# A change to a kernel

A Trainium2 kernel in Tile. Each change is traced through the code before it is run; then its result is given, and at the end why.

## The inputs

From the reference program:

~~~python
kernel_name = 'mk_metaformer_d2_conv_nhwc96_c05b38'
~~~

The reference program's inputs, by name, type and shape:

~~~text
x: float32 [8, 128, 128, 96]
L0_conv_w1: float32 [192, 96]
L0_conv_soa1_scale: float32 [1]
L0_conv_soa1_bias: float32 [1]
L0_conv_cw0: float32 [16, 9, 192, 2]
L0_conv_cw1: float32 [8, 4, 192, 2]
L0_conv_cw2: float32 [24, 13, 192, 2]
L0_conv_sp_w: float32 [48, 96]
L0_conv_bn_gamma: float32 [48]
L0_conv_bn_beta: float32 [48]
L0_conv_bn_mean: float32 [48]
L0_conv_bn_var: float32 [48]
L0_conv_fc1: float32 [36, 144]
L0_conv_mlp_scale: float32 [1]
L0_conv_mlp_bias: float32 [1]
L0_conv_fc2: float32 [576, 36]
L0_conv_w2: float32 [96, 192]
L0_ffn_W1: float32 [384, 96]
L0_ffn_b1: float32 [384]
L0_ffn_W2: float32 [96, 384]
L0_ffn_b2: float32 [96]
L1_conv_w1: float32 [192, 96]
L1_conv_soa1_scale: float32 [1]
L1_conv_soa1_bias: float32 [1]
L1_conv_cw0: float32 [16, 9, 192, 2]
L1_conv_cw1: float32 [8, 4, 192, 2]
L1_conv_cw2: float32 [24, 13, 192, 2]
L1_conv_sp_w: float32 [48, 96]
L1_conv_bn_gamma: float32 [48]
L1_conv_bn_beta: float32 [48]
L1_conv_bn_mean: float32 [48]
L1_conv_bn_var: float32 [48]
L1_conv_fc1: float32 [36, 144]
L1_conv_mlp_scale: float32 [1]
L1_conv_mlp_bias: float32 [1]
L1_conv_fc2: float32 [576, 36]
L1_conv_w2: float32 [96, 192]
L1_ffn_W1: float32 [384, 96]
L1_ffn_b1: float32 [384]
L1_ffn_W2: float32 [96, 384]
L1_ffn_b2: float32 [96]
~~~

## The kernel

This version passes the check below. Parts that the changes do not touch are left out, as marked.

~~~python
from contextlib import ExitStack
import numpy as np
import concourse.bass as bass
import concourse.tile as tile
from concourse import mybir
from concourse._compat import with_exitstack
from concourse.masks import make_identity
F32 = mybir.dt.float32
F16 = mybir.dt.float16
F8 = mybir.dt.float8e5
AF = mybir.ActivationFunctionType
ALU = mybir.AluOpType
AX = mybir.AxisListType
PSUM = bass.MemoryType.PSUM
DRAM = bass.MemoryType.DRAM
B, H, W, C = 8, 128, 128, 96
M = 2 * C
NS = 3
SC = 48
RHID = 36
HID = 4 * C
NKW = W // 2 + 1
HH = H // 2
SCALES = ((16, 9), (8, 4), (24, 13))
NHS = sum(h for h, _ in SCALES)
NWS = sum(w for _, w in SCALES)
NG = 2 * NHS
GP = 112
RG = 8
RH = RG // 2
NRG = H // RG
KC = 4
NKC = NKW // KC
PACK = NKC // 2
GK = 68
UM = 48
UN = 8
NU = NG // UN
NA, NY = 3, 3
LAG = 3
UAHEAD, UPAUSE, UEND = 3, 18, 36
EVENTS_AFTER = ("P", 9)
WE = M + SC
NORM_ACT, NORM_ACT_TAIL = (4, 5, 6, 7), (1, 3, 4, 5, 6, 7)
CAST_ACT, CAST_ACT_TAIL = (0, 1, 2), (0,)
SD_POOL_RAMP = ((0, 1),)
TICK = (
    ("P", 0, 3), ("F", 7, 1), ("S", 6, 0), ("P", 3, 1), ("S", 22, -2), ("S", 2, 1),
    ("S", 23, -2), ("P", 1, 2), ("F", 8, 1), ("S", 3, 1), ("S", 7, 0), ("F", 12, 0),
    ("F", 13, 0), ("S", 8, 0), ("S", 16, -1), ("P", 4, 1), ("P", 12, -1), ("P", 13, -1),
    ("F", 0, 2), ("S", 17, -1), ("F", 14, 0), ("N", 0, 0), ("P", 5, 0), ("S", 9, 0),
    ("F", 9, 1), ("N", 1, 0), ("S", 18, -1), ("F", 15, 0), ("P", 14, -1), ("S", 19, -1),
    ("F", 10, 1), ("S", 0, 3), ("P", 15, -1), ("N", 2, 0), ("P", 16, -1), ("S", 10, 0),
    ("F", 16, 0), ("P", 6, 0), ("S", 11, 0), ("P", 17, -1), ("P", 7, 0), ("S", 12, 0),
    ("S", 4, 1), ("F", 11, 1), ("P", 18, -1), ("P", 8, 0), ("P", 19, -1), ("P", 2, 2),
    ("F", 17, 0), ("P", 20, -1), ("S", 20, -1), ("S", 5, 1), ("F", 18, 0), ("S", 13, 0),
    ("F", 1, 2), ("P", 9, 0), ("S", 21, -1), ("P", 10, 0), ("S", 1, 2), ("F", 2, 2),
    ("F", 3, 2), ("P", 11, 0), ("S", 14, 0), ("S", 15, 0), ("F", 4, 2), ("F", 5, 2),
    ("F", 6, 2),
)
GATE = {
    1: ((19, 0), (30, 1), (41, 2), (50, 3), (55, 4), (58, 5), (63, 6)),
    2: ((3, 7), (19, 8), (27, 9), (35, 10)),
}
RISE = (
    ("F", 7, 1), ("P", 1, 2), ("P", 0, 3), ("P", 13, -1), ("U", 0, 0), ("F", 12, 0),
    ("P", 3, 1), ("P", 5, 0), ("N", 0, 0), ("U", 1, 0), ("P", 4, 1), ("F", 13, 0),
    ("U", 2, 0), ("P", 14, -1), ("P", 6, 0), ("P", 15, -1), ("F", 8, 1), ("P", 16, -1),
    ("P", 17, -1), ("F", 14, 0), ("P", 7, 0), ("P", 18, -1), ("F", 9, 1), ("P", 8, 0),
    ("F", 10, 1), ("P", 19, -1), ("P", 20, -1), ("N", 1, 0), ("F", 15, 0), ("F", 11, 1),
    ("P", 9, 0), ("F", 0, 3), ("P", 10, 0), ("P", 11, 0), ("F", 16, 0), ("F", 1, 2),
    ("F", 2, 2), ("N", 2, 0), ("F", 3, 2), ("F", 17, 0), ("P", 12, 0), ("P", 2, 2),
    ("F", 4, 2), ("F", 5, 2), ("F", 18, 0), ("F", 6, 2),
)
RISE_GATE = {
    1: ((8, 0), (25, 1), (29, 2), (37, 3), (38, 4), (42, 5), (45, 6)),
    2: ((7, 7), (24, 8), (30, 9), (32, 10)),
}
FALL = (
    ("S", 14, -1), ("F", 0, 2), ("S", 6, 0), ("F", 17, -1), ("S", 1, 1), ("S", 19, -2),
    ("S", 0, 2), ("F", 7, 1), ("S", 7, 0), ("F", 18, -1), ("F", 8, 1), ("S", 23, -3),
    ("S", 2, 1), ("S", 15, -1), ("F", 12, 0), ("S", 3, 1), ("N", 0, 0), ("S", 20, -2),
    ("S", 16, -1), ("S", 8, 0), ("S", 21, -2), ("S", 9, 0), ("S", 17, -1), ("S", 10, 0),
    ("S", 18, -1), ("F", 1, 2), ("N", 1, 0), ("F", 9, 1), ("S", 11, 0), ("S", 12, 0),
    ("F", 13, 0), ("F", 10, 1), ("S", 13, 0), ("N", 2, 0), ("F", 14, 0), ("S", 4, 1),
    ("F", 2, 2), ("F", 15, 0), ("S", 5, 1), ("F", 3, 2), ("F", 4, 2), ("F", 16, 0),
    ("S", 22, -2), ("F", 11, 1), ("F", 5, 2), ("F", 6, 2),
)
RAMP = (
    ("U", 0, 0), ("P", 0, 4), ("P", 13, 0), ("U", 1, 0), ("P", 20, -1), ("P", 7, 1),
    ("P", 1, 4), ("U", 2, 0), ("P", 3, 2), ("P", 4, 2), ("P", 8, 1), ("N", 1, -1),
    ("P", 14, 0), ("N", 0, 0), ("N", 2, -1), ("P", 2, 3), ("P", 9, 1), ("P", 10, 1),
    ("P", 15, 0), ("P", 11, 1), ("P", 16, 0), ("P", 17, 0), ("P", 18, 0), ("P", 19, 0),
    ("P", 5, 2), ("P", 12, 1), ("P", 6, 2),
)
TAIL = (
    ("N", 1, -1), ("S", 14, -2), ("S", 20, -3), ("S", 15, -2), ("S", 8, -1), ("S", 21, -3),
    ("S", 0, 2), ("S", 9, -1), ("S", 16, -2), ("S", 17, -2), ("N", 2, -1), ("S", 10, -1),
    ("S", 4, 0), ("S", 5, 0), ("S", 18, -2), ("S", 22, -3), ("S", 1, 1), ("S", 2, 1),
    ("S", 19, -2), ("S", 3, 1), ("S", 11, -1), ("N", 0, 0), ("S", 12, -1), ("S", 6, 0),
    ("S", 7, 0), ("S", 23, -3), ("S", 13, -1),
)
RAMP_BANKS = {
    "pa0": 0, "pa1": 1, "pw0": 2, "pw1": 2, "pt_a": 1, "ps_u": 0, "ps_v0": 3, "ps_v1": 4,
}
BANKS = {
    "ps_g": 4, "ph": 3, "pl": 4, "pa0": 1, "pa1": 0, "pw0": 0, "pw1": 0, "pt_a": 0,
    "pf0": 1, "pf1": 0, "py0": 2, "py1": 2, "pz0": 3, "pz1": 4, "pi0": 3, "pi1": 4,
    "ps_r0": 3, "ps_r1": 4, "pt_c": 1, "pm0": 2, "pm1": 2, "pm2": 0, "po": 1, "px": 3,
    "pg": 3,
}
RISE_BANKS = {
    "ps_g": 3, "ph": 3, "pl": 3, "pa0": 2, "pa1": 0, "pw0": 0, "pw1": 2, "pt_a": 2,
    "pf0": 0, "pf1": 2, "py0": 1, "py1": 1, "pz0": 3, "pz1": 4, "pi0": 3, "pi1": 4,
    "px": 3, "pg": 3, "ps_u": 0, "ps_v0": 3, "ps_v1": 4,
}
FALL_BANKS = {
    "pf0": 0, "pf1": 2, "py0": 1, "py1": 1, "pz0": 3, "pz1": 4, "pi0": 3, "pi1": 4,
    "ps_r0": 3, "ps_r1": 4, "pt_c": 0, "pm0": 1, "pm1": 2, "pm2": 0, "po": 2, "px": 4,
}
TAIL_BANKS = {
    "ps_r0": 3, "ps_r1": 4, "pt_c": 0, "pm0": 0, "pm1": 2, "pm2": 2, "po": 1,
}
LAYER_INS = (
    "conv_w1", "conv_soa1_scale", "conv_soa1_bias", "cw", "conv_sp_w", "conv_bn_gamma",
    "conv_bn_beta", "conv_bn_mean", "conv_bn_var", "conv_fc1", "conv_mlp_scale",
    "conv_mlp_bias", "conv_fc2", "conv_w2", "ffn_W1", "ffn_b1", "ffn_W2", "ffn_b2",
)
def _cubic(t, a=-0.75):
    t = abs(t)
    if t <= 1.0:
        return (a + 2) * t**3 - (a + 3) * t**2 + 1.0
    if t < 2.0:
        return a * t**3 - 5 * a * t**2 + 8 * a * t - 4 * a
    return 0.0
def _resize_mat(old, new):
    m = np.zeros((new, old), np.float32)
    for j in range(new):
        s = j * (old - 1) / (new - 1)
        f = int(np.floor(s))
        for k in range(-1, 3):
            m[j, min(max(f + k, 0), old - 1)] += _cubic(s - (f + k))
    return m
def _constants():
    n = np.arange(128)
# ... lines 146 to 157 left out
    for p in range(2):
        c, s = cos[:HH, p:HH:2].copy(), -sin[:HH, p:HH:2]
        two = np.full((1, HH // 2), 2.0)
        if p == 0:
# ... lines 162 to 185 left out
    for i in range(M // UM):
        rw4[32 * i : 32 * i + NWS] = rw
    made = dict(
        dft=f_w, fwd=np.stack(fwd, 1), inv=np.stack(inv, 1), idft=d, rh=rh2, rw=rw4,
        fwd0=fwd0, inv0=inv0, rh0=rh0.reshape(GP, 128),
    )
    return {k: np.ascontiguousarray(v, dtype=np.float32) for k, v in made.items()}
def _bc(ap, n):
    p, a = ap.shape
    return ap.unsqueeze(2).to_broadcast([p, a, n])
def _bc_mid(ap, n):
    p, a = ap.shape
    return ap.unsqueeze(1).to_broadcast([p, n, a])
@with_exitstack
def metaformer_kernel(ctx: ExitStack, tc: tile.TileContext, x, cst, layers, out):
    nc = tc.nc
    mm = nc.tensor.matmul
    dram = ctx.enter_context(tc.tile_pool(name="dram", bufs=1, space=DRAM))
    const = ctx.enter_context(tc.tile_pool(name="const", bufs=1))
    pp = ctx.enter_context(tc.tile_pool(name="psum", bufs=1, space=PSUM))
    banks = dict(BANKS, ps_w=3)
    on_act, on_pool = {}, {}
    def bank2(name):
        return pp.tile([128, 2, 512], F32, name=name, tag=f"d{banks[name]}")
    def bank1(name):
        return pp.tile([128, 512], F32, name=name, tag=f"s{banks[name]}")
    nc.scalar.preload_act_table_set("natural_log_exp_and_others")
    ident = const.tile([128, 128], F32, name="ident")
    make_identity(nc, ident)
    ident8 = const.tile([128, 128], F8, name="ident8")
    nc.vector.tensor_copy(ident8, ident, saturate=False)
    kt = {}
    def constants(*names):
        for k in names:
            kt[k] = const.tile(list(cst[k].shape), F32, name=f"k_{k}")
            nc.sync.dma_start(kt[k], cst[k])
    ones = const.tile([128, 1], F32, name="ones")
    nc.vector.memset(ones, 1.0)
    mid = [dram.tile([W, H, C], F32, name=f"mid{b}") for b in range(B)]
    u_d = [dram.tile([NKW, GP, M], F32, name=f"u_d{l}") for l in range(len(layers))]
    a_d = [dram.tile([128, HH, 2, M], F32, name=f"a_d{i}") for i in range(NA)]
    y_d = [dram.tile([128, HH, 2, C], F32, name=f"y_d{i}") for i in range(NY)]
    def load_filters(l, p):
        cws[l] = us.tile([128, UM, NG], F32, name="cw")
        for i in range(M // UM):
            nc.sync.dma_start(cws[l][32 * i : 32 * i + NWS], p["cw"][:, i * UM : (i + 1) * UM, :])
    def filters(i):
        l, n0 = i // NU, i % NU * UN
        pu = bank2("ps_u")
        pss = [pu[:NKW, i, : UN * UM] for i in range(2)]
        pss += [bank1(f"ps_v{i}")[:NKW, : UN * UM] for i in range(2)]
        for i in range(M // UM):
            mm(
                pss[i].rearrange("p (n m) -> p n m", m=UM),
                kt["rw"][32 * i : 32 * i + NWS],
                cws[l][32 * i : 32 * i + NWS, :, n0 : n0 + UN].rearrange("p m n -> p n m"),
                start=True,
                stop=True,
            )
        yield
        u = us.tile([NKW, UN, M], F32, name="u", bufs=3)
        uv = u.rearrange("p n (i m) -> p i n m", m=UM)
        for i, ps in enumerate(pss):
            o = ps.rearrange("p (n m) -> p n m", m=UM)
            if i < 2:
                nc.scalar.copy(uv[:, i], o)
            else:
                nc.vector.tensor_copy(uv[:, i], o)
# ... lines 254 to 258 left out
    def padding(l):
        dst = u_d[l][:, NHS:64, :].rearrange("k (a n) m -> k a (n m)", n=4)
        nc.sync.dma_start(dst, _bc_mid(pad, 4))
    K1 = C + 1
    temps = [{}, {}]
    def load(l, name, shape, view):
        temps[l][name] = us.tile(shape, F32, name=name)
        nc.sync.dma_start(temps[l][name], view)
        return temps[l][name]
    def kept(l, name, shape, dtype=F32):
        wts[l][name] = const.tile(shape, dtype, name=f"{name}_{l}")
        return wts[l][name]
    def row(v, n):
        return v.partition_broadcast(n)
    def projection_weights(l, p):
        bva = load(l, "bva", [K1, SC], row(p["conv_bn_var"], K1))
# ... lines 275 to 277 left out
        raw = us.tile([C, WE], F32, name="raw")
# ... lines 279 to 287 left out
        bns = us.tile([K1, SC], F32, name="bns")
        t0 = us.tile([K1, SC], F32, name="bn_t0")
# ... lines 290 to 298 left out
        cen = us.tile([C, C], F32, name="cen")
# ... lines 300 to 312 left out
    def other_weights(l, p):
        wt = wts[l]
        fc1g = load(l, "fc1g", [C, RHID], p["conv_fc1"][:C, :])
        fc1s = us.tile([2 * SC, RHID], F32, name="fc1s")
# ... lines 317 to 376 left out
    xTs = [const.tile([C + 1, RG, 128], F32, name=f"xT{i}") for i in range(2)]
    for t in xTs:
        nc.vector.memset(t[C:], 1.0)
    rwT = const.tile([C, 2, 128], F32, name="rwT")
    nc.vector.memset(rwT, 0.0)
    eps = const.tile([128, 2, RG], F32, name="eps")
    for i, e in enumerate((1e-6, 1e-5)):
        nc.vector.memset(eps[:, i], e)
    ab = ctx.enter_context(tc.tile_pool(name="ab", bufs=2))
    early = ExitStack()
    us = early.enter_context(tc.tile_pool(name="us", bufs=1))
    pad = us.tile([NKW, 4 * M], F32, name="pad")
    nc.gpsimd.memset(pad, 0.0)
    def rows(ap, g, s):
        v = ap.rearrange("(a w) (s h) c -> w a s h c", a=2, s=2)
        return v[:, :, s, g * RH : (g + 1) * RH, :]
    def pixel_rows(ap, g, p, a):
        v = ap.rearrange("(a w) (s h) c -> w a s (h c)", a=2, s=2)
        h = g * RH + 2 * p
        return v[:, a, :, h * C : (h + 2) * C]
    class Norms:
        def __init__(self):
            self.st, self.slots = None, []
        def stats(self, slot, xt):
            if self.st is None:
                self.st = ab.tile([128, 2, RG, 6], F32, name="st")
            for j in range(RG):
                nc.vector.bn_stats(self.st[:, slot, j, :], xt[:, j, :])
            self.slots.append(slot)
            return self
        def steps(self):
            if not self.slots:
                yield from [None] * 3
                return
            sl = slice(min(self.slots), max(self.slots) + 1)
            def new(name):
                return ab.tile([128, 2, RG], F32, name=f"n_{name}")
# ... lines 414 to 417 left out
            sm = ab.tile([128, 2, RG, 2], F32, name="n_sm")
# ... lines 419 to 437 left out
        def __init__(self, l, b):
            self.l, self.b, self.wt = l, b, wts[l]
            self.n = l * B + b
            self.src = x[b] if l == 0 else mid[b]
            self.dst = out[b] if l == len(layers) - 1 else mid[b]
            self.a, self.y = a_d[self.n % NA], y_d[self.n % NY]
    def pixels(jb, g):
        wt = jb.wt
        xt = ab.tile([128, 2, 2, 2 * C], F32, name="xt", bufs=3)
        for p in range(2):
            for a in range(2):
                nc.sync.dma_start(xt[64 * p : 64 * p + 64, a], pixel_rows(jb.src, g, p, a))
        yield
        if g == 0:
            jb.gs = ab.tile([C, NRG], F32, name="gs")
            jb.acc = ab.tile([128, 4, SC], F32, name="acc")
        xt = xt.rearrange("p a s (j c) -> p (a s j) c", c=C)
        nm = norms[-1].stats(0, xt)
        yield
        rs = nm.rs[:, 0]
        xn = ab.tile([128, RG, C], F32, name="xn_a")
        nc.gpsimd.tensor_tensor(xn, xt, _bc(rs, C), ALU.mult)
        yield
        pt = bank2("pt_a").rearrange("p a (r t) -> p (a r) t", t=128)[:C]
        for j in range(RG):
            nc.tensor.transpose(pt[:, j, :], xn[:, j, :], ident)
        yield
        xT = xTs[g % 2]
        nc.scalar.activation(xT[:C], pt, AF.Copy, accum_out=jb.gs[:, g : g + 1])
        yield
        sds = []
        for j in range(2):
            pw = bank2(f"pw{j}")[:, :, : 2 * WE]
            for a in range(2):
                for i in range(2):
                    o = pw[:, a, i * WE : (i + 1) * WE]
                    mm(o, xT[:, 4 * a + 2 * i + j, :], wt["w1"], start=True, stop=True)
            yield
            r = ab.tile([128, 2, 2, WE], F32, name="r")
            nc.scalar.activation(r.rearrange("p a s c -> p a (s c)"), pw, AF.Relu)
            yield
            xs = ab.tile([128, 2, 2, M], F32, name="xs")
            nc.scalar.activation(xs, r[:, :, :, :M], AF.Square)
            yield
            rc = r[:, :, :, M:].rearrange("p a s c -> p (a s) c")
            if g == 0 and j == 0:
                nc.gpsimd.tensor_copy(jb.acc, rc)
            else:
                nc.gpsimd.tensor_tensor(jb.acc, jb.acc, rc, ALU.add)
            yield
            sd = ab.tile([128, 2, 2, M], F32, name="sd")
            for e, op in enumerate((ALU.add, ALU.subtract)):
                on = nc.gpsimd if (j, e) in on_pool["sd"] else nc.vector
                on.tensor_tensor(sd[:, e], xs[:, 0], xs[:, 1], op)
            sds.append(sd)
            yield
        pas = []
        for j, sd in enumerate(sds):
            pa = bank2(f"pa{j}")[:, :, : 2 * M]
            for p in range(2):
                for e in range(2):
                    mm(
                        pa[64 * e : 64 * e + 64, p].rearrange("q (s m) -> q s m", m=M),
                        wt["dft"][64 * p : 64 * p + 64, 64 * e : 64 * e + 64],
                        sd[64 * p : 64 * p + 64, e],
                        start=True,
                        stop=True,
                    )
            pas.append(pa.rearrange("q p (s m) -> q p s m", m=M))
            yield
        at = ab.tile([128, RH, 2, M], F32, name="at")
        av = at.rearrange("q (p j) e m -> q p j e m", j=2)
        for j, pa in enumerate(pas):
            lo = ab.tile([128, 2, M], F32, name="lo")
            nc.scalar.copy(lo, pa[:, :, 1, :])
            yield
            nc.vector.tensor_tensor(av[:, :, j, 0, :], pa[:, :, 0, :], lo, ALU.add)
            nc.vector.tensor_tensor(av[:, :, j, 1, :], pa[:, :, 0, :], lo, ALU.subtract)
            if j == 0:
                yield
        nc.sync.dma_start(jb.a[:, g * RH : (g + 1) * RH], at)
        yield
    def gate(jb):
        wt = jb.wt
        gsum = ab.tile([C, 1], F32, name="gsum", bufs=1)
        nc.vector.tensor_reduce(gsum, jb.gs, AX.X, ALU.add)
        sacc = ab.tile([128, 2, SC], F32, name="sacc", bufs=1)
        nc.vector.tensor_tensor(sacc, jb.acc[:, :2], jb.acc[:, 2:], ALU.add)
        yield
        ps = bank1("ps_g")[: 2 * SC, 0:1]
        mm(ps, sacc.rearrange("p r s -> p (r s)"), ones, start=True, stop=True)
        yield
        ssum = ab.tile([2 * SC, 1], F32, name="ssum", bufs=1)
        nc.vector.tensor_copy(ssum, ps)
        yield
        ph = bank1("ph")[:GK, 0:1]
        mm(ph, wt["fc1g"], gsum, start=True, stop=False)
        mm(ph, wt["fc1s"], ssum, start=False, stop=True)
        yield
        hr = ab.tile([GK, 1], F32, name="hr", bufs=1)
        hm = ab.tile([GK, 1], F32, name="hm", bufs=1)
# ... lines 539 to 542 left out
        pl = bank1("pl")[:C, : 2 * NS]
        for u in range(2):
            for s in range(NS):
                at = s * M + u * C
                mm(
                    pl[:, u * NS + s : u * NS + s + 1], wt["fc2"][:, at : at + C], hm,
                    start=True, stop=True,
                )
        yield
        lv = pl.rearrange("p (u s) -> p u s", s=NS)
        mx = ab.tile([C, 2], F32, name="mx", bufs=1)
        lg = ab.tile([C, 2, NS], F32, name="lg", bufs=1)
# ... lines 555 to 562 left out
        h0 = 0
        for s, (h, _) in enumerate(SCALES):
            to = rwT.rearrange("p u (r h) -> p u r h", r=2)[:, :, :, h0 : h0 + h]
            r, d = (
# ... lines 567 to 570 left out
        yield
        pg = bank1("pg")[:GP, :M]
        for u in range(2):
            nc.tensor.transpose(pg[:, u * C : (u + 1) * C], rwT[:, u, :GP], ident[:C, :C])
        yield
        rw = ab.tile([GP, M], F32, name="rw")
        nc.scalar.copy(rw, pg)
        jb.rw = rw
        yield
    def chunk(k):
        p0, c = (64, k) if k < PACK else (0, k - PACK)
        return k * KC, p0 + c * KC
    def frequencies(jb, k):
        wt = jb.wt
        k0, re = chunk(k)
        im, packed = re + 32, k == PACK
        n = KC + packed
        al = ab.tile([128, 2, KC, M], F32, name="al")
        ut = ab.tile([GP, KC + 1, M], F32, name="ut")
        av = jb.a.rearrange("k h e m -> h e k m")
        for p, first in enumerate((re, im)):
            for e in range(2):
                nc.sync.dma_start(al[64 * p : 64 * p + 64, e], av[:, e, first : first + KC])
        ud = u_d[jb.l].rearrange("k n m -> n k m")
        nc.sync.dma_start(ut[:, 1:], ud[:, k0 : k0 + KC])
        if packed:
            nc.sync.dma_start(ut[:, :1], ud[:, NKW - 1 :])
        yield
        nc.gpsimd.tensor_tensor(ut[:, -n:], ut[:, -n:], _bc_mid(jb.rw, n), ALU.mult)
        if packed:
            nc.vector.tensor_scalar(al[:HH, 0, 0, :], al[:HH, 0, 0, :], wt["dc"], None, ALU.add)
        yield
        alf = al.rearrange("p e k m -> p e (k m)")
        utf = ut.rearrange("p k m -> p (k m)")
        def filter_mm(j):
            pf = bank2(f"pf{j // 2}")
            for t in range(1 if packed and j == 0 else 0, 3):
                c0 = (j + 1) * M + 128 * t
                for i in range(2):
                    mm(
                        pf[:, i, t * 128 : (t + 1) * 128],
                        utf[64 * i : 64 * i + NHS, c0 : c0 + 128],
                        kt["rh"][64 * i : 64 * i + NHS, :],
                        start=True,
                        stop=True,
                    )
            return pf
        def filter_mm_packed():
            px = bank1("px").rearrange("p (t f) -> p t f", t=2)
            for t in range(2):
                pv = px[:, t, :256].rearrange("p (i b k) -> p i b k", b=2, k=HH // 2)
                for b in range(2):
                    c0 = (1 - b) * M + 128 * t
                    mm(
                        pv[:, :, b, :], utf[:, c0 : c0 + 128],
                        kt["rh0"].rearrange("p (i k) -> p i k", k=HH // 2),
                        start=True, stop=True,
                    )
            return px
        def fft_mm(j):
            py = bank2(f"py{j // 2}").rearrange("p a (b e k) -> p (a b) e k", e=2, k=128)
            pack = packed and j == 0
            for t in (0, 2, 1) if pack else range(3):
                c0 = j * M + 128 * t
                for e in range(2):
# ... lines 636 to 638 left out
                        parts = [(0, 64, f0), (64, 128, fe)]
                    for p0, p1, f in parts:
                        mm(py[p0:p1, t, e, :], alf[:, e, c0 + p0 : c0 + p1], f, start=True, stop=True)
            return py.rearrange("p t e (r k) -> p (t e) r k", k=HH)[:, :6]
        def filter_out(pf, px=None):
            cf = ab.tile([128, 2, 3, 128], F32, name="cf")
            pv = pf[:, :, : 3 * 128].rearrange("p r (t f) -> p r t f", f=128)
            if px is None:
                nc.scalar.copy(cf, pv)
                return cf
            xv = px[:, :, :256].rearrange("p t (r f) -> p r t f", f=128)
            nc.scalar.copy(cf[:, :, 0, :], xv[:, :, 0])
            nc.scalar.copy(cf[:64, :, 1, :], xv[:64, :, 1])
            nc.scalar.copy(cf[64:, :, 1, :], pv[64:, :, 1, :])
            nc.scalar.copy(cf[:, :, 2, :], pv[:, :, 2, :])
            return cf
        def products(yv, cf, pack):
            pr = ab.tile([128, 2, 6, 2, HH], F32, name="pr")
            cr, ci = (
                cf[:, i].rearrange("p t f -> p (t f)").rearrange("p (t k) -> p t k", k=HH)
                for i in range(2)
            )
            p0, p1 = pr[:, 0], pr[:, 1]
            crb = cr.unsqueeze(2).to_broadcast([128, 6, 2, HH])
            nc.vector.tensor_tensor(p0, yv, crb, ALU.mult)
            nc.vector.scalar_tensor_tensor(
                p1[:, :, 0, :], yv[:, :, 1, :], -1.0, ci, ALU.mult, ALU.mult
            )
            nc.vector.tensor_tensor(p1[:, :, 1, :], yv[:, :, 0, :], ci, ALU.mult)
            if pack:
                for q, te in ((slice(0, 64), slice(0, 3, 2)), (slice(64, 128), slice(0, 1))):
                    nc.vector.tensor_tensor(
                        p0[q, te, 1, :: HH // 2], yv[q, te, 1, :: HH // 2],
                        ci[q, te, :: HH // 2], ALU.mult,
                    )
            return pr
        def filtered(pr, pack):
            if pack:
                for q, te in ((slice(0, 64), slice(0, 3, 2)), (slice(64, 128), slice(0, 1))):
                    nc.gpsimd.memset(pr[q, 1, te, :, :: HH // 2], 0.0)
            xf = ab.tile([128, 3, 2, 128], F32, name="xf", bufs=3)
            nc.gpsimd.tensor_tensor(
                xf.rearrange("p t e f -> p (t e) f"),
                pr[:, 0].rearrange("p t r k -> p t (r k)"),
                pr[:, 1].rearrange("p t r k -> p t (r k)"),
                ALU.add,
            )
            return xf
        pf0 = filter_mm(0)
        yield
        pf1 = filter_mm(2)
        yield
        px = filter_mm_packed() if packed else None
        yield
        py0 = fft_mm(0)
        yield
        cf0 = filter_out(pf0, px)
        yield
        cf1 = filter_out(pf1)
        yield
        pr0 = products(py0, cf0, packed)
        yield
        xfs = [filtered(pr0, packed)]
        yield
        py1 = fft_mm(2)
        yield
        pr1 = products(py1, cf1, False)
        yield
        xfs.append(filtered(pr1, False))
        yield
        pz = [
            bank1(f"pz{t}")[:, : 4 * C].rearrange("p (j e c) -> p j e c", j=2, e=2)
            for t in range(2)
        ]
        for j, xf in enumerate(xfs):
            for e in range(2):
                for t in range(2):
# ... lines 716 to 729 left out
        zt = ab.tile([128, 2, KC * C], F32, name="zt")
# ... lines 731 to 742 left out
        yo = ab.tile([128, KC * C], F32, name="yo")
        nc.scalar.copy(yo, pi[0][:, : KC * C])
        yield
        yt = ab.tile([128, KC, 2, C], F32, name="yt")
        for s, op in enumerate((ALU.add, ALU.subtract)):
            nc.vector.tensor_tensor(
                yt[:, :, s, :],
# ... lines 750 to 752 left out
            )
        yv = jb.y.rearrange("k h s c -> h k (s c)")
        yi = yt.rearrange("p k s c -> p k (s c)")
        for p, first in enumerate((re, im)):
            nc.sync.dma_start(yv[:, first : first + KC], yi[64 * p : 64 * p + 64])
        yield
    pools = []
    def tokens(jb, g):
        wt = jb.wt
        v = pools[0].tile([128, RH, 2, C], F32, name="v", bufs=3)
        nc.sync.dma_start(v, jb.y[:, g * RH : (g + 1) * RH])
        xr = pools[0].tile([128, 2, RH, C], F32, name="xr", bufs=5)
        for s in range(2):
            nc.sync.dma_start(xr[64 * s : 64 * s + 64], rows(jb.src, g, s))
        yield
        pr = [bank1(f"ps_r{p}")[:, : RH * C] for p in range(2)]
        for p in range(2):
            for s in range(2):
                q = slice(64 * p, 64 * p + 64)
                mm(
                    pr[p][64 * s : 64 * s + 64].rearrange("p (h c) -> p h c", c=C),
                    kt["idft"][q],
                    v[q, :, s, :],
                    start=True,
                    stop=True,
                )
        yield
        xv = xr.rearrange("p a h c -> p a (h c)")
        nc.vector.tensor_tensor(xv, _bc_mid(pr[0], 2), xv, ALU.add)
        for a, op in enumerate((ALU.add, ALU.subtract)):
            nc.vector.tensor_tensor(xv[:, a], xv[:, a], pr[1], op)
        yield
# ... lines 785 to 787 left out
        xn = pools[0].tile([128, RG, C], F8, name="xn_c")
        for h in range(2):
            for j in range(RH * h, RH * h + RH):
                if j in on_act["norm"]:
                    nc.scalar.activation(
                        xn[:, j, :], x8[:, j, :], AF.Identity,
                        bias=nm.nb[:, 1, j : j + 1], scale=nm.rs[:, 1, j : j + 1],
                        saturate=False,
                    )
                else:
                    nc.vector.tensor_scalar(
                        xn[:, j, :], x8[:, j, :], nm.rs[:, 1, j : j + 1], nm.nb[:, 1, j : j + 1],
                        ALU.mult, ALU.add, saturate=False,
                    )
            yield
        pt = bank2("pt_c")[:C]
        for j in range(RG):
            o = pt[:, j // 4, (j % 4) * 128 : (j % 4 + 1) * 128]
            mm(o, xn[:, j, :], ident8, start=True, stop=True)
        yield
        xq = pools[0].tile([C, 2, 512], F8, name="xq")
        nc.scalar.activation(xq, pt, AF.Copy, saturate=False)
        yield
        h8 = pools[0].tile([128, 3, 1024], F8, name="h8")
        for k in range(3):
            pm = bank2(f"pm{k}")
            fk = wt["f1_q"][:, k * 128 : (k + 1) * 128]
            for s in range(2):
                mm(pm[:, s, :], fk, xq[:, s, :], start=True, stop=True)
            yield
            y16 = pools[0].tile([128, 2, 512], F16, name="y16", bufs=3)
            nc.scalar.copy(y16, pm)
            yield
            a16 = pools[0].tile([128, 2, 512], F16, name="a16", bufs=3)
            nc.vector.tensor_scalar(a16, y16, wt["b1"][:, k : k + 1], 0.0, ALU.add, ALU.max)
            yield
            hk = h8[:, k, :].rearrange("p (a b) -> p a b", a=2)
            if k in on_act["cast"]:
                nc.scalar.activation(hk, a16, AF.Copy, saturate=False)
            else:
                nc.gpsimd.tensor_copy(hk, a16, saturate=False)
            yield
        po = bank2("po")
        for j in range(RG):
            for k in range(3):
                mm(
                    po[:, j // 4, (j % 4) * C : (j % 4 + 1) * C],
                    h8[:, k, j * 128 : (j + 1) * 128],
                    wt["f2_q"][:, k, :],
# ... lines 837 to 840 left out
        o16 = pools[0].tile([128, RG, C], F16, name="o16")
        ov, pv = o16.rearrange("p (a b) c -> p a (b c)", a=2), po[:, :, : RH * C]
        if on_act["out"]:
            nc.scalar.copy(ov, pv)
        else:
            nc.vector.tensor_copy(ov, pv)
        yield
        nc.vector.tensor_tensor(o16, o16, _bc_mid(wt["b2"], RG), ALU.add)
        yield
        y = pools[0].tile([128, 2, RH, C], F32, name="y")
        nc.gpsimd.tensor_tensor(y.rearrange("p s h c -> p (s h) c"), x8, o16, ALU.add)
        for s in range(2):
            nc.sync.dma_start(rows(jb.dst, g, s), y[64 * s : 64 * s + 64])
        yield
    stages = {"P": pixels, "F": frequencies, "S": tokens}
    offset = {"P": 0, "F": NRG + LAG, "S": 2 * (NRG + LAG)}
    def group(i):
        i -= UAHEAD
        return min(i, NU - 1) if i < UPAUSE else min(i - UPAUSE + NU, 2 * NU - 1)
    jobs = [Job(l, b) for l in range(len(layers)) for b in range(B)]
    first, behind = max(a for _, _, a in RAMP), -min(a for _, _, a in TAIL)
    at, given, norms = {}, {}, []
    on_act.update(norm=NORM_ACT, cast=CAST_ACT, out=True)
    on_pool.update(sd=SD_POOL_RAMP)
    n = NRG * len(jobs)
    def advance(stage, step, last):
        for i in range(given.get((stage, step), 0), last + 1):
            if (stage, i) not in at:
# ... lines 869 to 874 left out
                else:
                    at[stage, i] = stages[stage](jobs[i // NRG], i % NRG)
            next(at[stage, i])
            given[stage, step] = i + 1
    offset["N"], offset["U"] = -first, 0
    with tc.manual_schedule():
# ... lines 881 to 885 left out
        for t in range(-first, n + offset["S"] + behind + 1):
# ... lines 887 to 900 left out
            if t == UEND:
                padding(1)
                early.close()
                pools.append(ctx.enter_context(tc.tile_pool(name="sb", bufs=2)))
# ... lines 905 to 918 left out
def kernel(**inputs):
# ... lines 920 to 923 left out
    def give(name, a):
        a = np.ascontiguousarray(a)
        arrays[f"in_{name}_dram"] = a
        dt = mybir.dt.from_np(a.dtype)
        return nc.dram_tensor(f"in_{name}_dram", a.shape, dt, kind="ExternalInput").ap()
# ... lines 929 to 946 left out
    out = nc.dram_tensor("out_0_dram", (B, W, H, C), F32, kind="ExternalOutput").ap()
# ... lines 948 to 952 left out
~~~

## The check

Each version is built for the chip and then run in the instruction-level simulator with its race detector on. The run must end, and the outputs must be finite and agree with the reference within bounds. A version can fail by a data race, a semaphore race, a deadlock, NaN or inf, wrong values, a read of memory that it has not written, or a refusal by the build. The simulator fills memory that was never written with NaN and refuses most reads of bytes that still belong to an earlier tile. Tile gives a tile its slot at its first write; tiles of one tag take their slots in the order in which the code first writes them, while other ready work may be reordered; a deadlock over slots is found when the kernel is built. The race detector takes semaphore waits and drains, with what follows from them, as order. Queue order serves between TensorE's matmuls and transposes, except in the row-tile case below; on another engine it does not order a compute instruction's write after an earlier compute instruction's read, whatever the distance. It also counts as data races, when nothing orders them, two engines on one PSUM bank and 32-partition quadrant, reads included; two matmuls from different row tiles of one tiling mode into one bank and quadrant; and two Pool instructions in which different Q7 cores both read or both write the same 16 partitions, the cores being counted from each operand's start partition. A wait on an engine's compute instruction covers its earlier compute instructions. Most reads of SBUF or PSUM bytes last written under another tensor's name are refused, padding included.

## Change 1, to the kernel above

~~~diff
--- before.py
+++ after.py
@@ -45,81 +45,86 @@
 CAST_ACT, CAST_ACT_TAIL = (0, 1, 2), (0,)
 SD_POOL_RAMP = ((0, 1),)
 TICK = (
-    ("P", 0, 3), ("F", 7, 1), ("S", 6, 0), ("P", 3, 1), ("S", 22, -2), ("S", 2, 1),
-    ("S", 23, -2), ("P", 1, 2), ("F", 8, 1), ("S", 3, 1), ("S", 7, 0), ("F", 12, 0),
-    ("F", 13, 0), ("S", 8, 0), ("S", 16, -1), ("P", 4, 1), ("P", 12, -1), ("P", 13, -1),
-    ("F", 0, 2), ("S", 17, -1), ("F", 14, 0), ("N", 0, 0), ("P", 5, 0), ("S", 9, 0),
-    ("F", 9, 1), ("N", 1, 0), ("S", 18, -1), ("F", 15, 0), ("P", 14, -1), ("S", 19, -1),
-    ("F", 10, 1), ("S", 0, 3), ("P", 15, -1), ("N", 2, 0), ("P", 16, -1), ("S", 10, 0),
-    ("F", 16, 0), ("P", 6, 0), ("S", 11, 0), ("P", 17, -1), ("P", 7, 0), ("S", 12, 0),
-    ("S", 4, 1), ("F", 11, 1), ("P", 18, -1), ("P", 8, 0), ("P", 19, -1), ("P", 2, 2),
-    ("F", 17, 0), ("P", 20, -1), ("S", 20, -1), ("S", 5, 1), ("F", 18, 0), ("S", 13, 0),
-    ("F", 1, 2), ("P", 9, 0), ("S", 21, -1), ("P", 10, 0), ("S", 1, 2), ("F", 2, 2),
-    ("F", 3, 2), ("P", 11, 0), ("S", 14, 0), ("S", 15, 0), ("F", 4, 2), ("F", 5, 2),
-    ("F", 6, 2),
+    ("P", 0, 3), ("P", 1, 2), ("F", 0, 1), ("F", 1, 1), ("S", 0, 2), ("S", 1, 1),
+    ("S", 2, 1), ("S", 3, 1), ("N", 0, 0), ("N", 1, 0), ("N", 2, 0), ("P", 2, 1),
+    ("P", 3, 0), ("P", 4, 0), ("P", 5, 0), ("P", 6, 0), ("P", 7, 0), ("P", 8, 0),
+    ("P", 9, 0), ("P", 10, 0), ("P", 11, 0), ("P", 12, 0), ("P", 13, 0), ("P", 14, 0),
+    ("P", 15, 0), ("P", 16, 0), ("P", 17, 0), ("P", 18, 0), ("P", 19, 0), ("P", 20, 0),
+    ("F", 2, 0), ("F", 3, 0), ("F", 4, 0), ("F", 5, 0), ("F", 6, 0), ("F", 7, 0),
+    ("F", 8, 0), ("F", 9, 0), ("F", 10, 0), ("F", 11, 0), ("F", 12, 0), ("F", 13, 0),
+    ("F", 14, 0), ("F", 15, 0), ("F", 16, 0), ("F", 17, 0), ("F", 18, 0), ("S", 4, 0),
+    ("S", 5, 0), ("S", 6, 0), ("S", 7, 0), ("S", 8, 0), ("S", 9, 0), ("S", 10, 0),
+    ("S", 11, 0), ("S", 12, 0), ("S", 13, 0), ("S", 14, 0), ("S", 15, 0), ("S", 16, 0),
+    ("S", 17, 0), ("S", 18, 0), ("S", 19, 0), ("S", 20, 0), ("S", 21, 0), ("S", 22, 0),
+    ("S", 23, 0),
 )
 GATE = {
-    1: ((19, 0), (30, 1), (41, 2), (50, 3), (55, 4), (58, 5), (63, 6)),
-    2: ((3, 7), (19, 8), (27, 9), (35, 10)),
+    1: ((0, 0), (0, 1), (0, 2), (0, 3), (0, 4), (0, 5), (0, 6)),
+    2: ((0, 7), (0, 8), (0, 9), (0, 10)),
 }
 RISE = (
-    ("F", 7, 1), ("P", 1, 2), ("P", 0, 3), ("P", 13, -1), ("U", 0, 0), ("F", 12, 0),
-    ("P", 3, 1), ("P", 5, 0), ("N", 0, 0), ("U", 1, 0), ("P", 4, 1), ("F", 13, 0),
-    ("U", 2, 0), ("P", 14, -1), ("P", 6, 0), ("P", 15, -1), ("F", 8, 1), ("P", 16, -1),
-    ("P", 17, -1), ("F", 14, 0), ("P", 7, 0), ("P", 18, -1), ("F", 9, 1), ("P", 8, 0),
-    ("F", 10, 1), ("P", 19, -1), ("P", 20, -1), ("N", 1, 0), ("F", 15, 0), ("F", 11, 1),
-    ("P", 9, 0), ("F", 0, 3), ("P", 10, 0), ("P", 11, 0), ("F", 16, 0), ("F", 1, 2),
-    ("F", 2, 2), ("N", 2, 0), ("F", 3, 2), ("F", 17, 0), ("P", 12, 0), ("P", 2, 2),
-    ("F", 4, 2), ("F", 5, 2), ("F", 18, 0), ("F", 6, 2),
+    ("P", 0, 3), ("P", 1, 2), ("F", 0, 1), ("F", 1, 1), ("N", 0, 0), ("N", 1, 0),
+    ("N", 2, 0), ("P", 2, 1), ("P", 3, 0), ("P", 4, 0), ("P", 5, 0), ("P", 6, 0),
+    ("P", 7, 0), ("P", 8, 0), ("P", 9, 0), ("P", 10, 0), ("P", 11, 0), ("P", 12, 0),
+    ("P", 13, 0), ("P", 14, 0), ("P", 15, 0), ("P", 16, 0), ("P", 17, 0), ("P", 18, 0),
+    ("P", 19, 0), ("P", 20, 0), ("U", 0, 0), ("U", 1, 0), ("U", 2, 0), ("F", 2, 0),
+    ("F", 3, 0), ("F", 4, 0), ("F", 5, 0), ("F", 6, 0), ("F", 7, 0), ("F", 8, 0),
+    ("F", 9, 0), ("F", 10, 0), ("F", 11, 0), ("F", 12, 0), ("F", 13, 0), ("F", 14, 0),
+    ("F", 15, 0), ("F", 16, 0), ("F", 17, 0), ("F", 18, 0),
 )
 RISE_GATE = {
-    1: ((8, 0), (25, 1), (29, 2), (37, 3), (38, 4), (42, 5), (45, 6)),
-    2: ((7, 7), (24, 8), (30, 9), (32, 10)),
+    1: ((0, 0), (0, 1), (0, 2), (0, 3), (0, 4), (0, 5), (0, 6)),
+    2: ((0, 7), (0, 8), (0, 9), (0, 10)),
 }
 FALL = (
-    ("S", 14, -1), ("F", 0, 2), ("S", 6, 0), ("F", 17, -1), ("S", 1, 1), ("S", 19, -2),
-    ("S", 0, 2), ("F", 7, 1), ("S", 7, 0), ("F", 18, -1), ("F", 8, 1), ("S", 23, -3),
-    ("S", 2, 1), ("S", 15, -1), ("F", 12, 0), ("S", 3, 1), ("N", 0, 0), ("S", 20, -2),
-    ("S", 16, -1), ("S", 8, 0), ("S", 21, -2), ("S", 9, 0), ("S", 17, -1), ("S", 10, 0),
-    ("S", 18, -1), ("F", 1, 2), ("N", 1, 0), ("F", 9, 1), ("S", 11, 0), ("S", 12, 0),
-    ("F", 13, 0), ("F", 10, 1), ("S", 13, 0), ("N", 2, 0), ("F", 14, 0), ("S", 4, 1),
-    ("F", 2, 2), ("F", 15, 0), ("S", 5, 1), ("F", 3, 2), ("F", 4, 2), ("F", 16, 0),
-    ("S", 22, -2), ("F", 11, 1), ("F", 5, 2), ("F", 6, 2),
+    ("F", 0, 1), ("F", 1, 1), ("S", 0, 2), ("S", 1, 1), ("S", 2, 1), ("S", 3, 1),
+    ("N", 0, 0), ("N", 1, 0), ("N", 2, 0), ("F", 2, 0), ("F", 3, 0), ("F", 4, 0),
+    ("F", 5, 0), ("F", 6, 0), ("F", 7, 0), ("F", 8, 0), ("F", 9, 0), ("F", 10, 0),
+    ("F", 11, 0), ("F", 12, 0), ("F", 13, 0), ("F", 14, 0), ("F", 15, 0), ("F", 16, 0),
+    ("F", 17, 0), ("F", 18, 0), ("S", 4, 0), ("S", 5, 0), ("S", 6, 0), ("S", 7, 0),
+    ("S", 8, 0), ("S", 9, 0), ("S", 10, 0), ("S", 11, 0), ("S", 12, 0), ("S", 13, 0),
+    ("S", 14, 0), ("S", 15, 0), ("S", 16, 0), ("S", 17, 0), ("S", 18, 0), ("S", 19, 0),
+    ("S", 20, 0), ("S", 21, 0), ("S", 22, 0), ("S", 23, 0),
 )
 RAMP = (
-    ("U", 0, 0), ("P", 0, 4), ("P", 13, 0), ("U", 1, 0), ("P", 20, -1), ("P", 7, 1),
-    ("P", 1, 4), ("U", 2, 0), ("P", 3, 2), ("P", 4, 2), ("P", 8, 1), ("N", 1, -1),
-    ("P", 14, 0), ("N", 0, 0), ("N", 2, -1), ("P", 2, 3), ("P", 9, 1), ("P", 10, 1),
-    ("P", 15, 0), ("P", 11, 1), ("P", 16, 0), ("P", 17, 0), ("P", 18, 0), ("P", 19, 0),
-    ("P", 5, 2), ("P", 12, 1), ("P", 6, 2),
+    ("P", 0, 4), ("P", 1, 4), ("N", 0, 0), ("N", 1, -1), ("N", 2, -1), ("P", 2, 3),
+    ("P", 3, 2), ("P", 4, 2), ("P", 5, 2), ("P", 6, 2), ("P", 7, 2), ("P", 8, 2),
+    ("P", 9, 2), ("P", 10, 2), ("P", 11, 2), ("P", 12, 2), ("P", 13, 2), ("P", 14, 2),
+    ("P", 15, 2), ("P", 16, 2), ("P", 17, 2), ("P", 18, 2), ("P", 19, 2), ("P", 20, 2),
+    ("U", 0, 0), ("U", 1, 0), ("U", 2, 0),
 )
 TAIL = (
-    ("N", 1, -1), ("S", 14, -2), ("S", 20, -3), ("S", 15, -2), ("S", 8, -1), ("S", 21, -3),
-    ("S", 0, 2), ("S", 9, -1), ("S", 16, -2), ("S", 17, -2), ("N", 2, -1), ("S", 10, -1),
-    ("S", 4, 0), ("S", 5, 0), ("S", 18, -2), ("S", 22, -3), ("S", 1, 1), ("S", 2, 1),
-    ("S", 19, -2), ("S", 3, 1), ("S", 11, -1), ("N", 0, 0), ("S", 12, -1), ("S", 6, 0),
-    ("S", 7, 0), ("S", 23, -3), ("S", 13, -1),
+    ("S", 0, 2), ("S", 1, 1), ("S", 2, 1), ("S", 3, 1), ("N", 0, 0), ("N", 1, 0),
+    ("N", 2, 0), ("S", 4, 0), ("S", 5, 0), ("S", 6, 0), ("S", 7, 0), ("S", 8, 0),
+    ("S", 9, 0), ("S", 10, 0), ("S", 11, 0), ("S", 12, 0), ("S", 13, 0), ("S", 14, 0),
+    ("S", 15, 0), ("S", 16, 0), ("S", 17, 0), ("S", 18, 0), ("S", 19, 0), ("S", 20, 0),
+    ("S", 21, 0), ("S", 22, 0), ("S", 23, 0),
 )
 RAMP_BANKS = {
-    "pa0": 0, "pa1": 1, "pw0": 2, "pw1": 2, "pt_a": 1, "ps_u": 0, "ps_v0": 3, "ps_v1": 4,
+    "pa0": 0, "pa1": 1, "pw0a": 2, "pw0b": 3, "pw1a": 2, "pw1b": 3, "pt_aa": 4, "pt_ab": 5,
+    "ps_u": 0, "ps_v0": 2, "ps_v1": 3,
 }
 BANKS = {
-    "ps_g": 4, "ph": 3, "pl": 4, "pa0": 1, "pa1": 0, "pw0": 0, "pw1": 0, "pt_a": 0,
-    "pf0": 1, "pf1": 0, "py0": 2, "py1": 2, "pz0": 3, "pz1": 4, "pi0": 3, "pi1": 4,
-    "ps_r0": 3, "ps_r1": 4, "pt_c": 1, "pm0": 2, "pm1": 2, "pm2": 0, "po": 1, "px": 3,
-    "pg": 3,
+    "ps_g": 3, "ph": 2, "pl": 3, "pa0": 1, "pa1": 0, "pw0a": 2, "pw0b": 3, "pw1a": 2,
+    "pw1b": 3, "pt_aa": 2, "pt_ab": 3, "pf0a": 4, "pf0b": 5, "pf1a": 2, "pf1b": 3, "py0": 0,
+    "py1": 0, "pz0": 4, "pz1": 5, "pi0": 2, "pi1": 3, "ps_r0": 2, "ps_r1": 3, "pt_ca": 4,
+    "pt_cb": 5, "pm0a": 2, "pm0b": 3, "pm1a": 2, "pm1b": 3, "pm2a": 2, "pm2b": 3, "po": 1,
+    "px": 2, "pg": 2,
 }
 RISE_BANKS = {
-    "ps_g": 3, "ph": 3, "pl": 3, "pa0": 2, "pa1": 0, "pw0": 0, "pw1": 2, "pt_a": 2,
-    "pf0": 0, "pf1": 2, "py0": 1, "py1": 1, "pz0": 3, "pz1": 4, "pi0": 3, "pi1": 4,
-    "px": 3, "pg": 3, "ps_u": 0, "ps_v0": 3, "ps_v1": 4,
+    "ps_g": 2, "ph": 2, "pl": 2, "pa0": 0, "pa1": 0, "pw0a": 2, "pw0b": 3, "pw1a": 2,
+    "pw1b": 3, "pt_aa": 2, "pt_ab": 3, "pf0a": 2, "pf0b": 3, "pf1a": 2, "pf1b": 3, "py0": 1,
+    "py1": 1, "pz0": 4, "pz1": 5, "pi0": 2, "pi1": 3, "px": 2, "pg": 2, "ps_u": 0,
+    "ps_v0": 2, "ps_v1": 3,
 }
 FALL_BANKS = {
-    "pf0": 0, "pf1": 2, "py0": 1, "py1": 1, "pz0": 3, "pz1": 4, "pi0": 3, "pi1": 4,
-    "ps_r0": 3, "ps_r1": 4, "pt_c": 0, "pm0": 1, "pm1": 2, "pm2": 0, "po": 2, "px": 4,
+    "pf0a": 2, "pf0b": 3, "pf1a": 2, "pf1b": 3, "py0": 1, "py1": 1, "pz0": 4, "pz1": 5,
+    "pi0": 2, "pi1": 3, "ps_r0": 2, "ps_r1": 3, "pt_ca": 2, "pt_cb": 3, "pm0a": 4, "pm0b": 5,
+    "pm1a": 2, "pm1b": 3, "pm2a": 2, "pm2b": 3, "po": 0, "px": 3,
 }
 TAIL_BANKS = {
-    "ps_r0": 3, "ps_r1": 4, "pt_c": 0, "pm0": 0, "pm1": 2, "pm2": 2, "po": 1,
+    "ps_r0": 2, "ps_r1": 3, "pt_ca": 2, "pt_cb": 3, "pm0a": 2, "pm0b": 3, "pm1a": 2, "pm1b": 3,
+    "pm2a": 2, "pm2b": 3, "po": 1,
 }
 LAYER_INS = (
     "conv_w1", "conv_soa1_scale", "conv_soa1_bias", "cw", "conv_sp_w", "conv_bn_gamma",
@@ -203,12 +208,14 @@
     dram = ctx.enter_context(tc.tile_pool(name="dram", bufs=1, space=DRAM))
     const = ctx.enter_context(tc.tile_pool(name="const", bufs=1))
     pp = ctx.enter_context(tc.tile_pool(name="psum", bufs=1, space=PSUM))
-    banks = dict(BANKS, ps_w=3)
+    banks = dict(BANKS, ps_w=2)
     on_act, on_pool = {}, {}
     def bank2(name):
         return pp.tile([128, 2, 512], F32, name=name, tag=f"d{banks[name]}")
     def bank1(name):
         return pp.tile([128, 512], F32, name=name, tag=f"s{banks[name]}")
+    def halves(name):
+        return [bank1(f"{name}{h}") for h in "ab"]
     nc.scalar.preload_act_table_set("natural_log_exp_and_others")
     ident = const.tile([128, 128], F32, name="ident")
     make_identity(nc, ident)
@@ -449,7 +456,7 @@
                 nc.sync.dma_start(xt[64 * p : 64 * p + 64, a], pixel_rows(jb.src, g, p, a))
         yield
         if g == 0:
-            jb.gs = ab.tile([C, NRG], F32, name="gs")
+            jb.gs = ab.tile([C, 2 * NRG], F32, name="gs")
             jb.acc = ab.tile([128, 4, SC], F32, name="acc")
         xt = xt.rearrange("p a s (j c) -> p (a s j) c", c=C)
         nm = norms[-1].stats(0, xt)
@@ -458,23 +465,28 @@
         xn = ab.tile([128, RG, C], F32, name="xn_a")
         nc.gpsimd.tensor_tensor(xn, xt, _bc(rs, C), ALU.mult)
         yield
-        pt = bank2("pt_a").rearrange("p a (r t) -> p (a r) t", t=128)[:C]
+        pts = [i.rearrange("p (r t) -> p r t", t=128)[:C] for i in halves("pt_a")]
         for j in range(RG):
-            nc.tensor.transpose(pt[:, j, :], xn[:, j, :], ident)
+            nc.tensor.transpose(pts[j // 4][:, j % 4, :], xn[:, j, :], ident)
         yield
         xT = xTs[g % 2]
-        nc.scalar.activation(xT[:C], pt, AF.Copy, accum_out=jb.gs[:, g : g + 1])
+        for a, pt in enumerate(pts):
+            nc.scalar.activation(
+                xT[:C, 4 * a : 4 * a + 4], pt, AF.Copy,
+                accum_out=jb.gs[:, 2 * g + a : 2 * g + a + 1],
+            )
         yield
         sds = []
         for j in range(2):
-            pw = bank2(f"pw{j}")[:, :, : 2 * WE]
-            for a in range(2):
+            pws = [i[:, : 2 * WE] for i in halves(f"pw{j}")]
+            for a, pw in enumerate(pws):
                 for i in range(2):
-                    o = pw[:, a, i * WE : (i + 1) * WE]
+                    o = pw[:, i * WE : (i + 1) * WE]
                     mm(o, xT[:, 4 * a + 2 * i + j, :], wt["w1"], start=True, stop=True)
             yield
             r = ab.tile([128, 2, 2, WE], F32, name="r")
-            nc.scalar.activation(r.rearrange("p a s c -> p a (s c)"), pw, AF.Relu)
+            for a, pw in enumerate(pws):
+                nc.scalar.activation(r[:, a].rearrange("p s c -> p (s c)"), pw, AF.Relu)
             yield
             xs = ab.tile([128, 2, 2, M], F32, name="xs")
             nc.scalar.activation(xs, r[:, :, :, :M], AF.Square)
@@ -603,12 +615,12 @@
         alf = al.rearrange("p e k m -> p e (k m)")
         utf = ut.rearrange("p k m -> p (k m)")
         def filter_mm(j):
-            pf = bank2(f"pf{j // 2}")
+            pf = halves(f"pf{j // 2}")
             for t in range(1 if packed and j == 0 else 0, 3):
                 c0 = (j + 1) * M + 128 * t
                 for i in range(2):
                     mm(
-                        pf[:, i, t * 128 : (t + 1) * 128],
+                        pf[i][:, t * 128 : (t + 1) * 128],
                         utf[64 * i : 64 * i + NHS, c0 : c0 + 128],
                         kt["rh"][64 * i : 64 * i + NHS, :],
                         start=True,
@@ -642,15 +654,17 @@
             return py.rearrange("p t e (r k) -> p (t e) r k", k=HH)[:, :6]
         def filter_out(pf, px=None):
             cf = ab.tile([128, 2, 3, 128], F32, name="cf")
-            pv = pf[:, :, : 3 * 128].rearrange("p r (t f) -> p r t f", f=128)
+            pv = [i[:, : 3 * 128].rearrange("p (t f) -> p t f", f=128) for i in pf]
             if px is None:
-                nc.scalar.copy(cf, pv)
+                for r in range(2):
+                    nc.scalar.copy(cf[:, r], pv[r])
                 return cf
             xv = px[:, :, :256].rearrange("p t (r f) -> p r t f", f=128)
             nc.scalar.copy(cf[:, :, 0, :], xv[:, :, 0])
             nc.scalar.copy(cf[:64, :, 1, :], xv[:64, :, 1])
-            nc.scalar.copy(cf[64:, :, 1, :], pv[64:, :, 1, :])
-            nc.scalar.copy(cf[:, :, 2, :], pv[:, :, 2, :])
+            for r in range(2):
+                nc.scalar.copy(cf[64:, r, 1, :], pv[r][64:, 1, :])
+                nc.scalar.copy(cf[:, r, 2, :], pv[r][:, 2, :])
             return cf
         def products(yv, cf, pack):
             pr = ab.tile([128, 2, 6, 2, HH], F32, name="pr")
@@ -800,23 +814,25 @@
                         ALU.mult, ALU.add, saturate=False,
                     )
             yield
-        pt = bank2("pt_c")[:C]
+        pts = [i[:C] for i in halves("pt_c")]
         for j in range(RG):
-            o = pt[:, j // 4, (j % 4) * 128 : (j % 4 + 1) * 128]
+            o = pts[j // 4][:, (j % 4) * 128 : (j % 4 + 1) * 128]
             mm(o, xn[:, j, :], ident8, start=True, stop=True)
         yield
         xq = pools[0].tile([C, 2, 512], F8, name="xq")
-        nc.scalar.activation(xq, pt, AF.Copy, saturate=False)
+        for a, pt in enumerate(pts):
+            nc.scalar.activation(xq[:, a], pt, AF.Copy, saturate=False)
         yield
         h8 = pools[0].tile([128, 3, 1024], F8, name="h8")
         for k in range(3):
-            pm = bank2(f"pm{k}")
+            pm = halves(f"pm{k}")
             fk = wt["f1_q"][:, k * 128 : (k + 1) * 128]
             for s in range(2):
-                mm(pm[:, s, :], fk, xq[:, s, :], start=True, stop=True)
+                mm(pm[s], fk, xq[:, s, :], start=True, stop=True)
             yield
             y16 = pools[0].tile([128, 2, 512], F16, name="y16", bufs=3)
-            nc.scalar.copy(y16, pm)
+            for s in range(2):
+                nc.scalar.copy(y16[:, s], pm[s])
             yield
             a16 = pools[0].tile([128, 2, 512], F16, name="a16", bufs=3)
             nc.vector.tensor_scalar(a16, y16, wt["b1"][:, k : k + 1], 0.0, ALU.add, ALU.max)
~~~

### Trace

**Step 1. Hunks in order.**
- Schedules TICK, GATE, RISE, RISE_GATE, FALL, RAMP and TAIL become nearly sequential. They alter the emission order of the generator steps.
- Bank tables: double-bank tags are now d0 and d1; single-bank tags are s2, s3, s4 and s5. The names `pw`, `pt_a`, `pf`, `pt_c` and `pm` split into an `a` and a `b` half.
- `banks = dict(BANKS, ps_w=2)`, and a new `halves`.
- `jb.gs` grows to `[C, 2 * NRG]`, with two accumulator columns per group.
- `pixels`: transposes go to two tiles, with two Copy activations; `pw` becomes two tiles, with two Relu activations.
- `filter_mm` and `filter_out`: `pf` is a list of two tiles, and the copies are split by r.
- `tokens`: `pt_c` and `pm` are split, with copies per half.

**Step 2. PSUM space.** Before: d0, d1, d2 (6 banks) and s3, s4 (2 banks), 8 in total. After: `bank2` is called for `ps_u`, `pa`, `py` and `po`, all mapped to 0 or 1, so 4 banks. `bank1` names map to 2, 3, 4 or 5, so 4 banks. The total is 8 banks of 2 KiB, exactly full. `ps_w` was 3, and only s3 existed then, so it is a single-bank name and s2 fits. Every printed call finds its key: `pt_aa`, `pt_ab`, `pw0a` to `pw1b`, `pf0a` to `pf1b`, `pt_ca`, `pt_cb`, `pm0a` to `pm2b`.

**Step 3. The gs accumulators.** Are all columns written before the gate reads them? Group g writes columns 2g and 2g+1: g=0 gives 0, 1; g=7 gives 14, 15; g=15 gives 30, 31. With NRG = 128/8 = 16 the tile has 32 columns, and `nc.vector.tensor_reduce(gsum, jb.gs, AX.X, ALU.add)` sums them all. The value is the same sum in another order. Closed by the loop `for a, pt in enumerate(pts)`. SBUF growth is 64 bytes per buffer.

**Step 4. Pixel indices.** Transpose j goes to `pts[j // 4][:, j % 4, :]`: j=0 in half 0 slot 0, j=3 in slot 3, j=7 in half 1 slot 3. `xT[:C, 4 * a : 4 * a + 4]` puts them back at rows 0-3 and 4-7. In pw, `2 * WE` = 2·240 = 480 fp32 fits the 512 of a bank. `r[:, a]` gets half a, both written before Square reads `r`. Engines and operands are legal: TensorE writes PSUM and ScalarE reads it.

**Step 5. Norms and gate order.** Does P step 2 find its statistics? P 1 has lookahead 2 and P 2 lookahead 1, so the statistics of group t+1 were emitted at tick t-1 and N 0-2 ran in that tick. In RAMP, P 1 has lookahead 4, P 2 has 3, and N 2 at -1 precedes P 2. `jb.rw` is used at F step 1, entry 3 of TICK, while the gate steps are set at index 0. The driver that applies GATE and the body of `advance` are left out; the printed tables show no misorder here.

**Step 6. pa0 and pa1 in RISE.** Both are now 0, tag d0 with bufs=1. `pixels` writes pa0, yields, writes pa1, yields, then reads pa0. The pa1 matmul must wait for pa0's readers: the copy into `lo` on ScalarE and two VectorE operations. Does any of them need pa1 or a later matmul? The first `lo` copy needs only pa0, and the two `tensor_tensor` need pa0 and `lo`. By data dependencies this is a stall rather than a ring; whether a manual schedule accepts a release emitted after the wait is not printed.

**Step 7. pf and px on the packed chunk.** F steps: 0 load, 1 multiply, 2 `pf0 = filter_mm(0)`, 3 `pf1 = filter_mm(2)`, 4 `px`, 5 py0, 6 `cf0 = filter_out(pf0, px)`, 7 `cf1 = filter_out(pf1)`. The new TICK emits 2 to 7 consecutively. Chunk k == PACK: NKW = 65, KC = 4, NKC = 16, PACK = 8, so it comes once in every image.

Slots with BANKS: pf0a s4, pf0b s5, pf1a s2, pf1b s3, px s2. Each tag has one slot. Step 3 gives pf1a slot s2. Step 4, `px = filter_mm_packed()`, first writes another s2 tile, so its matmul needs pf1a released, meaning its reader must be done. That reader is `nc.scalar.copy(cf[:, r], pv[r])` with r=0 in `filter_out(pf1)`.

Can this reader go first? In code order it follows `nc.scalar.copy(cf[:, :, 0, :], xv[:, :, 0])`, which reads px, on the same ScalarE queue, a strict FIFO. Could a reordering save it? Both destinations are tiles named `cf`, with one tag, and their first writes keep the code's order. cf0's first write is precisely the copy that reads px, so cf1's copy from pf1a cannot precede it. The ring is: px matmul waits for cf1's copy of pf1a; cf1's copy follows cf0's first write; that write waits for the px matmul.

**Step 8. The same place in the other tables.** RISE_BANKS: pf0a 2, pf0b 3, pf1a 2, pf1b 3, px 2. Here pf1a already waits for pf0a's reader. On the packed chunk, pf0's reading comes in `filter_out(pf0, px)`: its first copy needs px, px's slot s2 comes after pf1a, and pf1a waits for pf0a. The ring closes one step earlier. FALL_BANKS: pf1b 3 and px 3, the same ring through s3. In the passing version, px was s3 or s4 while pf0 and pf1 held d tags of their own, so nothing closed.

On an ordinary chunk (px is None) of RISE, pf1a waits for cf0's copies, which need only pf0: no ring.

**Step 9. Remaining places.** pz s4/s5 and pi s2/s3 are separate tags. `tokens`: pt_c is read into `xq` before pm0 is written, and each pm is read into y16 before the next pm. The ps_r tiles are read before pt_c. `xq[:, a]` and `y16[:, s]` are covered by both halves. Packed `filter_out` writes cf[64:, r, 1], cf[:, r, 2], cf[:64, :, 1] and cf[:, :, 0], all of cf. No wrong index was found.

**Step 10. Weighing.** The indices, accumulator columns and space all hold. The slot ring at the packed chunk is certain on any ordering that keeps first writes per tag, and it occurs in the first image. It is found while the kernel is built, before any values exist, so a slot deadlock is the forecast; the pa0/pa1 sharing of RISE could only report the same kind sooner.

Verdict before the run: it deadlocks (chance of passing: 4 in 100).

### Result

The version deadlocked.

~~~text
DeadlockException: Deadlock detected!
Tile pf1a_3995 (needed by I-3997, InstMatmult from kernel.py::622) is waiting for a slot of tag 's2' of pool 'psum' (bufs=1); all of that tag's slots are held by pf0a_3989.
If the tiles on a line above must be live at the same time, raise bufs= for their tag or give some of them another tag.
  line 964, in kernel: with tile.TileContext(nc) as tc:
~~~

## Trying a fix

Step 8 found it: under RISE_BANKS pf1a_3995 needs I-3997's slot s2, held by pf0a_3989. Step 7 has the BANKS ring. A repair must keep pf0, pf1 and px in separate slots; with four single banks taken, px needs a double bank, in all three tables.

~~~diff
--- before.py
+++ after.py
@@ -110,16 +110,16 @@
     "py1": 0, "pz0": 4, "pz1": 5, "pi0": 2, "pi1": 3, "ps_r0": 2, "ps_r1": 3, "pt_ca": 4,
     "pt_cb": 5, "pm0a": 2, "pm0b": 3, "pm1a": 2, "pm1b": 3, "pm2a": 2, "pm2b": 3, "po": 1,
-    "px": 2, "pg": 2,
+    "px": 1, "pg": 2,
 }
 RISE_BANKS = {
     "ps_g": 2, "ph": 2, "pl": 2, "pa0": 0, "pa1": 0, "pw0a": 2, "pw0b": 3, "pw1a": 2,
-    "pw1b": 3, "pt_aa": 2, "pt_ab": 3, "pf0a": 2, "pf0b": 3, "pf1a": 2, "pf1b": 3, "py0": 1,
-    "py1": 1, "pz0": 4, "pz1": 5, "pi0": 2, "pi1": 3, "px": 2, "pg": 2, "ps_u": 0,
+    "pw1b": 3, "pt_aa": 2, "pt_ab": 3, "pf0a": 4, "pf0b": 5, "pf1a": 2, "pf1b": 3, "py0": 1,
+    "py1": 1, "pz0": 4, "pz1": 5, "pi0": 2, "pi1": 3, "px": 0, "pg": 2, "ps_u": 0,
     "ps_v0": 2, "ps_v1": 3,
 }
 FALL_BANKS = {
-    "pf0a": 2, "pf0b": 3, "pf1a": 2, "pf1b": 3, "py0": 1, "py1": 1, "pz0": 4, "pz1": 5,
+    "pf0a": 4, "pf0b": 5, "pf1a": 2, "pf1b": 3, "py0": 1, "py1": 1, "pz0": 4, "pz1": 5,
     "pi0": 2, "pi1": 3, "ps_r0": 2, "ps_r1": 3, "pt_ca": 2, "pt_cb": 3, "pm0a": 4, "pm0b": 5,
-    "pm1a": 2, "pm1b": 3, "pm2a": 2, "pm2b": 3, "po": 0, "px": 3,
+    "pm1a": 2, "pm1b": 3, "pm2a": 2, "pm2b": 3, "po": 0, "px": 0,
 }
 TAIL_BANKS = {
@@ -629,5 +629,5 @@
             return pf
         def filter_mm_packed():
-            px = bank1("px").rearrange("p (t f) -> p t f", t=2)
+            px = bank2("px")[:, 0].rearrange("p (t f) -> p t f", t=2)
             for t in range(2):
                 pv = px[:, t, :256].rearrange("p (i b k) -> p i b k", b=2, k=HH // 2)
~~~

In each table pf0 takes s4 and s5, pf1 s2 and s3, and px and py0 take different d tags, so no packed copy waits for a slot held by a later reader. PSUM stays at two double and four single tags, eight banks. The wanted half of px is still 512 columns. The remaining risk is a race or a second ring in the new schedule that the first deadlock hid; the printed step order shows none. Chance of passing: 80 in 100.

The patched version passed the check.

The patched version passed the check; it was not run on a chip. The patch cures the fault: the ring is gone. It gives up px's single bank, so px now shares a `d` tag. The hunks were run together, so none is proven alone. "A repair must keep pf0, pf1 and px in separate slots" is too strong: emitting px before pf1 would allow the `BANKS` sharing. "pf1a_3995 needs I-3997's slot s2" misreads the message: I-3997 is the matmul that needs the tile pf1a_3995, and that tile waits for the slot of tag `s2`. The message rules out `BANKS`, where pf0a is in s4. That `RISE_BANKS` rather than `FALL_BANKS`, which also puts pf0a and pf1a in s2, was in force is likely, resting on the left-out driver.

## Why change 1 failed

The deciding rules are one slot per tag (`bufs=1`, from the code), first writes of a tag in code order (from the check's statement), and ScalarE's instructions issued in the order written (`with tc.manual_schedule():`, from the code). Before the change, pf0 and pf1 held different `d` tags and px an `s` tag in each table that names them, so px's slot never waited for a reader of either.

On a chip. The build stops while the instructions are being ordered, so no program exists and nothing reaches a chip.

The trace in hindsight. Step 8 decided it.

Step 7 followed the `BANKS` variant, pf1a against px, which the message does not name. The build stopped first at what is likely the RISE variant, so the `BANKS` ring was not run.

Step 6 left open the pa0/pa1 sharing in RISE. The patched version keeps both at 0 and passes, so that sharing is a wait and not a ring. Step 8's "no ring" for ordinary chunks agrees with the place of the stop: from pf0a_3989 to pf1a_3995 there is room for pf0a, pf0b and four matmuls. `range(1 if packed and j == 0 else 0, 3)` gives four only on the packed chunk and six otherwise.

The use of RISE at that tick rests on the left-out driver.

To carry over. When double-bank PSUM tiles are split over single-slot tags, walk the conditional branch too: if a tile's reader waits behind a read of a later tile, that later tile may not share its tag, nor may a tile first written between them whose write the later tile's write must wait for, by a slot or by its queue.
